# Tail of the routed experts: per-group completion marks for the last choice, separate output buffers for the last four pairs, and merged final stores

A Trainium2 kernel in raw Bass, reviewed for correctness before it was run.

## The reference

~~~python
import numpy as np
import jax
import jax.numpy as jnp
def _softmax(x, axis=-1):
    return jax.nn.softmax(x, axis=axis)
def _gelu(x):
    return jax.nn.gelu(x, approximate=True)
def _silu(x):
    return jax.nn.silu(x)
def _sigmoid(x):
    return jax.nn.sigmoid(x)
def _layernorm(x, axis=-1, eps=1e-05):
    m = jnp.mean(x, axis=axis, keepdims=True)
    v = jnp.var(x, axis=axis, keepdims=True)
    return (x - m) / jnp.sqrt(v + eps)
def _scatter_add(tgt, idx, src, axis=0):
    return tgt.at[idx].add(src)
def _segment_sum(src, seg, n):
    return jax.ops.segment_sum(src, seg, n)
kernel_name = 'mk_adaln_d1_jaxref_r8_71baa8'
def setup_inputs(seed: int=0):
    np.random.seed(seed)
    _w = jnp.asarray
    def _L0_attn_setup():
        import jax, jax.numpy as jnp
        import numpy as np
        HIDDEN = 256
        KEY = 256
        EPS = 1e-05
        key = jax.random.key(seed)
        k1, k2, k3 = jax.random.split(key, 3)
        B, S = (4, 256)
        x = jax.random.normal(k1, (B, S, HIDDEN), dtype=jnp.float32)
        bq = 1.0 / np.sqrt(HIDDEN)
        qkv = jax.random.uniform(k2, (HIDDEN, KEY * 3), minval=-bq, maxval=bq, dtype=jnp.float32)
        bo = 1.0 / np.sqrt(KEY)
        o_proj = jax.random.uniform(k3, (KEY, HIDDEN), minval=-bo, maxval=bo, dtype=jnp.float32)
        gamma = jnp.ones((HIDDEN,), dtype=jnp.float32)
        beta = jnp.zeros((HIDDEN,), dtype=jnp.float32)
        return {'x': x, 'qkv': qkv, 'o_proj': o_proj, 'gamma': gamma, 'beta': beta}
    _L0_attn_in = _L0_attn_setup()
    def _L0_ffn_setup():
        import jax, jax.numpy as jnp
        import numpy as np
        TOP_K = 4
        key = jax.random.key(seed)
        ks = jax.random.split(key, 8)
        B, S, D, E, H, HS = (2, 256, 256, 16, 128, 512)
        scaled = lambda k, shape, fan: jax.random.normal(k, shape, jnp.float32) * fan ** (-0.5)
        return {'x': jax.random.normal(ks[0], (B, S, D), jnp.float32), 'w_router': scaled(ks[1], (D, E), D), 'we1': scaled(ks[2], (E, D, H), D), 'we3': scaled(ks[3], (E, D, H), D), 'we2': scaled(ks[4], (E, H, D), H), 'ws1': scaled(ks[5], (D, HS), D), 'ws3': scaled(ks[6], (D, HS), D), 'ws2': scaled(ks[7], (HS, D), HS)}
    _L0_ffn_in = _L0_ffn_setup()
    _L0_c = _w((lambda *s: np.random.randn(*s).astype(np.float32) * 0.05)(2, 256))
    _L0_wmod = _w((lambda *s: np.random.randn(*s).astype(np.float32) * 0.05)(256, 6 * 256) * 256 ** (-0.5))
    _d = {'L0_attn_x': _L0_attn_in['x'], 'L0_attn_qkv': _L0_attn_in['qkv'], 'L0_attn_o_proj': _L0_attn_in['o_proj'], 'L0_attn_gamma': _L0_attn_in['gamma'], 'L0_attn_beta': _L0_attn_in['beta'], 'L0_ffn_w_router': _L0_ffn_in['w_router'], 'L0_ffn_we1': _L0_ffn_in['we1'], 'L0_ffn_we3': _L0_ffn_in['we3'], 'L0_ffn_we2': _L0_ffn_in['we2'], 'L0_ffn_ws1': _L0_ffn_in['ws1'], 'L0_ffn_ws3': _L0_ffn_in['ws3'], 'L0_ffn_ws2': _L0_ffn_in['ws2'], 'L0_c': _L0_c, 'L0_wmod': _L0_wmod}
    _x0 = _d['L0_attn_x']
    _d['L0_attn_x'] = jax.random.normal(jax.random.fold_in(jax.random.key(seed), 1), (2, 1024, 256), dtype=_x0.dtype)
    del _x0
    return _d
def reference(L0_attn_x, L0_attn_qkv, L0_attn_o_proj, L0_attn_gamma, L0_attn_beta, L0_ffn_w_router, L0_ffn_we1, L0_ffn_we3, L0_ffn_we2, L0_ffn_ws1, L0_ffn_ws3, L0_ffn_ws2, L0_c, L0_wmod):
    def _L0_attn_ref(x, qkv, o_proj, gamma, beta):
        import jax, jax.numpy as jnp
        import numpy as np
        HIDDEN = 256
        KEY = 256
        EPS = 1e-05
        residual = x
        mu = jnp.mean(x, axis=-1, keepdims=True)
        var = jnp.mean((x - mu) ** 2, axis=-1, keepdims=True)
        x_norm = (x - mu) / jnp.sqrt(var + EPS) * gamma + beta
        q = x_norm @ qkv[:, :KEY]
        k = x_norm @ qkv[:, KEY:2 * KEY]
        v = x_norm @ qkv[:, 2 * KEY:]
        scale = 1.0 / jnp.sqrt(jnp.float32(KEY))
        scores = jnp.einsum('bsk,btk->bst', q, k) * scale
        S_len = x.shape[1]
        causal = jnp.tril(jnp.ones((S_len, S_len), dtype=bool))
        scores = jnp.where(causal[None], scores, -jnp.inf)
        attn = jax.nn.softmax(scores, axis=-1)
        out = attn @ v
        out = out @ o_proj
        return out + residual
    def _L0_ffn_ref(x, w_router, we1, we3, we2, ws1, ws3, ws2):
        import jax, jax.numpy as jnp
        import numpy as np
        TOP_K = 4
        B, S, D = x.shape
        T = B * S
        E = w_router.shape[1]
        xt = x.reshape(T, D)
        probs = jax.nn.softmax(xt @ w_router, axis=-1)
        top_w, top_i = jax.lax.top_k(probs, TOP_K)
        top_w = top_w / jnp.sum(top_w, axis=-1, keepdims=True)
        cw = jnp.zeros((T, E), xt.dtype).at[jnp.arange(T)[:, None], top_i].add(top_w)
        g = jax.nn.silu(jnp.einsum('td,edh->teh', xt, we1)) * jnp.einsum('td,edh->teh', xt, we3)
        g = g * cw[:, :, None]
        moe_out = jnp.einsum('teh,ehd->td', g, we2)
        shared = jax.nn.silu(xt @ ws1) * (xt @ ws3) @ ws2
        k = TOP_K
        out = shared / (k + 1) + moe_out * (k / (k + 1))
        return out.reshape(B, S, D)
    x = L0_attn_x
    mod = (_silu(L0_c) @ L0_wmod).reshape(L0_c.shape[0], 6, 1, -1)
    sa, ca, ga, sb, cb, gb = (mod[:, 0], mod[:, 1], mod[:, 2], mod[:, 3], mod[:, 4], mod[:, 5])
    ga = (2 * (ga >= 0) - 1) * jnp.maximum(jnp.abs(ga), 0.25)
    gb = (2 * (gb >= 0) - 1) * jnp.maximum(jnp.abs(gb), 0.25)
    h = _layernorm(x, axis=-1) * (1 + ca) + sa
    x = x + ga * _L0_attn_ref(h, L0_attn_qkv, L0_attn_o_proj, L0_attn_gamma, L0_attn_beta)
    h = _layernorm(x, axis=-1) * (1 + cb) + sb
    x = x + gb * _L0_ffn_ref(h, L0_ffn_w_router, L0_ffn_we1, L0_ffn_we3, L0_ffn_we2, L0_ffn_ws1, L0_ffn_ws3, L0_ffn_ws2)
    return x
_drawn_inputs = setup_inputs
def setup_inputs(seed=0):
    import zlib
    import numpy as np
    out = dict(_drawn_inputs(seed))
    spreads = {'L0_attn_gamma': (1.0, 0.6), 'L0_attn_beta': (0.0, 0.8)}
    factors = {'L0_attn_qkv': 5.127,
     'L0_attn_o_proj': 5.288,
     'L0_ffn_w_router': 3.585,
     'L0_ffn_we1': 3.366,
     'L0_ffn_we3': 3.273,
     'L0_ffn_we2': 3.227,
     'L0_ffn_ws1': 7.321,
     'L0_ffn_ws3': 6.899,
     'L0_ffn_ws2': 6.845}
    for name, (base, spread) in spreads.items():
        noise = np.random.default_rng([zlib.crc32(name.encode()), seed]).standard_normal(out[name].shape)
        drawn = base * np.exp(spread * noise) if base else spread * noise
        out[name] = jnp.asarray(drawn.astype(out[name].dtype))
    for name, factor in factors.items():
        out[name] = (out[name] * factor).astype(out[name].dtype)
    return out
~~~

## The kernel before

This version passed the check below.

Parts that the change does not touch are left out, as marked.

~~~python
from contextlib import ExitStack
import concourse.bass as bass
from concourse import mybir
F32 = mybir.dt.float32
F32R = mybir.dt.float32r
I32 = mybir.dt.int32
U32 = mybir.dt.uint32
ALU = mybir.AluOpType
ACT = mybir.ActivationFunctionType
AX = mybir.AxisListType
PE_ENGINE, SP_ENGINE, DVE_ENGINE = mybir.EngineType.PE, mybir.EngineType.SP, mybir.EngineType.DVE
P = 128
D = 256
DC = D // P
B, S = 2, 1024
T = B * S
NT = S // P
TILES = B * NT
E = 16
TOPK = 4
H = 128
HS = 512
SH = HS // H
EX = SH + E
TB = 512
NB = T // TB
BT = TB // P
EPS = 1e-5
BANK = 512
MASKED = -1e30
GATE_FLOOR = 0.25
WX = 3 * D
# ... lines 33 to 37 left out
FIRST = -5
LAST = TILES
KEY_SLOTS = NT + 2
ROW = D + 2 * E
CAP = T
XG_ROWS = E * CAP + P
NTL = (T * TOPK - E) // P + E + 1
NPAIR = NTL // 2
UNITS_SH = NB * SH
RING = 4
Y_ROWS = T * (TOPK + 1) + 2 * RING * P
LOADS = ((7, 12), (0, 4), (4, 7), (12, 16))
LOAD_OF = {e: n for n, (first, end) in enumerate(LOADS) for e in range(first, end)}
def tiles_of(n):
    return range(1 if n == NPAIR - 1 else 2)
def loads_of(n):
    return sum(len(tiles_of(m)) for m in range(n % RING, n + 1, RING))
def products(n):
    return sum(1 + len(tiles_of(m)) for m in range(n + 1))
OWN = 6
RINGED = NPAIR - OWN
def own_loads():
    return sum(len(tiles_of(n)) for n in range(RINGED, NPAIR))
OWN_BEHIND = {5 + 3 * m: RINGED + m for m in range(OWN)}
def kept(n):
    return sum(len(tiles_of(m)) for m in range(n + 1))
TAIL = 3
ADDED_AHEAD = {NPAIR - 3: NB - 1, NPAIR - 2: 0, NPAIR - 1: 1}
def slot_of(t):
    return t if t < KEY_SLOTS else t - KEY_SLOTS
def key_runs(first, end):
    runs = []
    for t in range(first, end):
        if runs and slot_of(t) == runs[-1][1] + runs[-1][2]:
            runs[-1][2] += 1
        else:
            runs.append([t - first, slot_of(t), 1])
    return runs
def units_of(t):
    row, i = divmod(t, NT)
    first = row * UNITS + (i if i < BT else BT + 2 * (i - BT))
    return [(first + n // BT, n, min(BT, i + 1 - n)) for n in range(0, i + 1, BT)]
UNITS = BT + 2 * (NT - BT)
PT_RING = 3
def tile_of_unit(u):
    row, v = divmod(u, UNITS)
    return row * NT + (v if v < BT else BT + (v - BT) // 2)
NG = TILES // BT
SENDS = {9: 4, 10: 4, 11: 4, 12: 4, 13: 4, 14: 4, 15: 4, 16: 4}
RANKED_AT = (7, 11, 15)
RESIDUAL_BY_VECTOR = 12
def norms_of(s):
    if s < 0:
        ahead = [[(n, t)] for n, t in ((1, s + 5), (2, s + 4)) if t >= 0]
        return ahead[::-1] if s == -3 else ahead
    later = ((1, s + 4), (2, s + 3)) if s > 0 else ()
    group = [(n, t) for n, t in (*later, (3, s - 2)) if 0 <= t < TILES]
    return [group] if group else []
POWERS = {}
for _group in (g for s in range(FIRST, LAST + 2) for g in norms_of(s)):
# ... lines 98 to 102 left out
UNITS_FIRST = 12
QUERY_FIRST = {1: 3, 2: 3, 3: 1}
def adaln_block(nc, x, qkv, o_proj, gamma, beta, w_router, we1, we3, we2, ws1, ws3, ws2, c_in, wmod, out):
    xg = nc.dram_tensor("xg_rows", (XG_ROWS, ROW), F32, kind="Internal").ap()
    yb = nc.dram_tensor("y_rows", (Y_ROWS, D), F32, kind="Internal").ap()
    ctx = ExitStack()
    with ctx:
        def sem(name):
            return ctx.enter_context(nc.semaphore(name))
        ORIGIN = (nc.sbuf_base + 31) // 32 * 32
        A, Bq, C, X1, HR = 0, 15360, 32768, 40960, 45056
        MISC = 49664
# ... lines 115 to 139 left out
        SCR = A + 13824
# ... lines 141 to 167 left out
        r_g = at("r_g", C + 5632, [P, 2, 2, H])
        x1 = at("x1", X1, [P, TILES, D])
        hrow = at("hrow", HR, [P, TILES, ROW])
        hrow_i = hrow[:].bitcast(I32)
        empty = at("empty", HR + (TILES - 1) * ROW, [P, ROW])
        xs = at("xs", HR, [P, RING, 2, ROW])
        xs_own = [at(f"xs_own{n}", where, [P, ROW]) for n, where in enumerate(
            (C + 2560, C + 6144, C + 6144 + ROW, C + 6144 + 2 * ROW,
             *range(Bq + 15360, Bq + 15360 + 7 * ROW, ROW)))]
        y_sb = at("y_sb", HR + RING * 2 * ROW, [P, RING, 2, D])
        y_in = [at(f"y_in{k}", where, [P, TILES, D]) for k, where in enumerate(
            (A + 6144, A + 6144 + TILES * D, Bq + 3072, Bq + 3072 + TILES * D))]
        mod_cols = sb("mod_cols", [P, B, 2, DC])
        gate_b = sb("gate_b", [P, B, D])
        ident = sb("ident", [P, P])
        ident_r = sb("ident_r", [P, P], F32R)
        MARKS = free[0]
        mask_r = sb("mask_r", [P, P], F32R)
        first_of = at("first_of", MARKS, [P, 1, NPAIR])
        sent_all = at("sent_all", MARKS + 40, [P, TOPK, RING])
        passed = at("passed", MARKS + 56, [P, TOPK, RING])
        marks = at("marks", MARKS + 72, [P, TOPK, RING], I32)
        earlier = sb("earlier", [P, P])
        ones = sb("ones", [P, P])
        tb = at("tb", free[0], [P, 8, E])
        aside = at("aside", free[0] + 8 * E, [P, 2, NTL])
        dest = aside[:, 1, :].bitcast(I32)
        h2f = sb("h2f", [P, 2, DC, P])
        wr = sb("wr", [P, DC, E])
        cols = sb("cols", [P, 4, DC])
        silu_c = sb("silu_c", [P, B, DC])
# ... lines 199 to 205 left out
        shift = sb("shift", [P, 3, 4])
        negmax = sb("negmax", [P, 4])
        rowsum = sb("rowsum", [P, 4])
        rinv = sb("rinv", [P, 4])
        tok_at = sb("tok_at", [P, TILES])
        region = sb("region", [P, E])
        steps = sb("steps", [P, E])
        lane = sb("lane", [P, 1])
        slot_u = sb("slot_u", [P, TILES, TOPK], I32)
        carry = sb("carry", [P, 2, E])
        lg = sb("lg", [P, 2, BT, E])
        top8 = sb("top8", [P, BT, 8])
        ends = at("ends", free[0], [P, NPAIR, 2, 2])
        above = sb("above", [P, BT, E])
        chosen = sb("chosen", [P, BT, E])
        nth = sb("nth", [P, BT, E])
        picked = sb("picked", [P, BT, E])
        cw = sb("cw", [P, BT, E])
        in_group = sb("in_group", [P, E, 1])
        reset_e = sb("reset_e", [P, BT, E])
        need = sb("need", [P, BT, 1])
        total = sb("total", [P, BT, 1])
        over = at("over", free[0], [P, E, E])
        matched = sb("matched", [P, TOPK, BT * E])
        tv = sb("tv", [P, 10])
        spare = sb("spare", [P, NTL])
# ... lines 232 to 235 left out
        KS = KEY_SLOTS * P
        V_HI, Q_HI, V_LO, Q_LO = 0, KEY_SLOTS * D, KEY_SLOTS * D + 2 * D, 2 * KEY_SLOTS * D + 2 * D
# ... lines 238 to 256 left out
        ps = ctx.enter_context(nc.psum_tensor("ps", [P, 8, BANK], F32))
# ... lines 258 to 264 left out
        LG_AT, RANK_AT, COUNT_AT = D, D + 4 * E, D + 8 * E
# ... lines 266 to 317 left out
        out_t = out.rearrange("b (i p) d -> (b i) p d", p=P)
        def load_routed(eng, first, end, sem_):
            for c in range(DC):
                rows = slice(c * P, (c + 1) * P)
                for w, to in ((we1, w1_at(c)), (we3, w3_at(c))):
                    eng.dma_start(w_raw_r[:, first:end, to:to + H],
                                  w[first:end, rows, :].rearrange("e p h -> p e h")).then_inc(sem_, 16)
            eng.dma_start(w_raw_r[:, first:end, W2:WX], we2[first:end].rearrange("e p d -> p e d")).then_inc(sem_, 16)
        def rows_of(n):
            if n < RINGED:
                return [xs[:, n % RING, i, :] for i in tiles_of(n)]
            return [xs_own[2 * (n - RINGED) + i][:] for i in tiles_of(n)]
        def rows_loaded(eng, n):
            if n < RINGED:
                eng.wait_ge(s_xs[n % RING], 16 * loads_of(n))
            else:
                eng.wait_ge(s_own, 16 * own_loads())
        def whole(b):
            return [m[:, b * BT:(b + 1) * BT, :] for m in y_in]
        block = ctx.enter_context(nc.Block())
        @block.sync
        def _(sp):
            with nc.allow_non_contiguous_dma(reason="small column loads"):
                sp.dma_start(cols[:, 2:2 + B, :], c_in.rearrange("b (c p) -> p b c", p=P)).then_inc(s_ld_c, 16)
            def token_tile(t):
                done(sp, "resid", t - 4)
                sp.dma_start(x_in[:, t % 4, :], x_t[t // NT, t % NT]).then_inc(s_x[t % 4], 16)
# ... lines 345 to 382 left out
            sp.wait_ge(s_gb, 1)
            for n, (first, end) in enumerate(LOADS):
                if n == 1:
                    done(sp, "vq", TILES - 1)
                if n == 2:
                    done(sp, "pT", B * UNITS - 1)
                if n == 3:
                    done(sp, "pv", TILES - 1)
                load_routed(sp, first, end, s_ld_w[n])
            sp.wait_ge(s_places, 3)
            place = [nc.alloc_register(SP_ENGINE, f"place{n}") for n in range(16)]
            sp.wait_ge(s_marks, 1)
            counts = [[sp.value_load(marks[0:1, k, r:r + 1], min_val=32, max_val=16 * loads_of(NPAIR - RING + r))
                       for r in range(RING)] for k in range(TOPK)]
            own_place = [nc.alloc_register(SP_ENGINE, f"own_place{n}") for n in range(2)]
            def load_rows(n, of, loaded):
                for i in tiles_of(n):
                    row = sp.snap(of[i], min_val=0, max_val=XG_ROWS - P)
                    sp.dma_start(rows_of(n)[i], xg[bass.ds(row, P), :]).then_inc(loaded, 16)
            for n in range(RINGED):
                if n % 8 == 0:
                    sp.load(place, places[0:1, 2 * n:2 * n + 16])
                if n == 0:
                    sp.wait_ge(s_sent, 16 * TILES * TOPK)
                if n >= RING:
                    sp.wait_ge(s_rxlo, n - RING + 1)
                load_rows(n, place[2 * (n % 8):2 * (n % 8) + 2], s_xs[n % RING])
                if n in OWN_BEHIND:
                    m = OWN_BEHIND[n]
                    sp.load(own_place, places[0:1, 2 * m:2 * m + 2])
                    if m == RINGED:
                        sp.wait_ge(s_y, UNITS_FIRST)
                        sp.wait_ge(s_shared, UNITS_FIRST // SH)
                    load_rows(m, own_place, s_own)
            for k in range(TOPK):
                for r in range(RING):
                    sp.wait_ge(s_back[r], counts[k][r])
                for b in (3, 0, 1, 2):
                    first = (1 + k) * T + b * TB
                    sp.dma_start(whole(b)[k], yb[first:first + TB, :].rearrange("(p t) d -> p t d", t=BT)
                                 ).then_inc(s_yin[max(k, 1) - 1][b], 16)
            for b in range(NB - 1):
                sp.wait_ge(s_done, b + 1)
                for t in range(b * BT, (b + 1) * BT):
                    sp.dma_start(out_t[t], x1[:, t, :]).then_inc(s_out, 16)
            for i in range(2):
                sp.wait_ge(s_done, NB + i)
                for t in range((2 * NB - 2 + i) * BT // 2, (2 * NB - 1 + i) * BT // 2):
                    sp.dma_start(out_t[t], x1[:, t, :]).then_inc(s_out, 16)
            for r in range(RING):
                sp.wait_ge(s_back[r], 16 * loads_of(NPAIR - RING + r))
            sp.wait_ge(s_out, 16 * TILES)
        @block.gpsimd
        def _(pool):
            nc.gpsimd.memset(eps[:], EPS).then_inc(s_eps, 1)
            nc.gpsimd.memset(ident[:], 1.0).then_inc(s_const, 1)
            nc.gpsimd.memset(mask_raw[:], 0.0).then_inc(s_const, 1)
            nc.gpsimd.memset(minus_half[:], -0.5).then_inc(s_const, 1)
            pool.wait_ge(s_const, 3)
            pool.wait_ge(s_eps, 1)
            nc.gpsimd.affine_select(out=ident[:], in_=ident[:], compare_op=ALU.is_equal, fill=0.0, base=0,
# ... lines 444 to 447 left out
            def router_constants():
                nc.gpsimd.memset(ones[:], 1.0).then_inc(s_ones2, 1)
                nc.gpsimd.memset(earlier[:], 1.0).then_inc(s_ones2, 1)
                nc.gpsimd.memset(carry[:], 0.0).then_inc(s_ones2, 1)
                nc.gpsimd.memset(reset_e[:], 1.0).then_inc(s_ones2, 1)
                pool.wait_ge(s_ones2, 4)
# ... lines 454 to 456 left out
                nc.gpsimd.iota(tok_at[:].rearrange("p (b t) -> p b t", t=BT), pattern=[[TB, NB], [1, BT]], base=0,
                               channel_multiplier=BT,
                               allow_small_or_imprecise_dtypes=True).then_inc(s_ones2, 1)
                nc.gpsimd.iota(region[:], pattern=[[CAP, E]], base=0, channel_multiplier=0,
                               allow_small_or_imprecise_dtypes=True).then_inc(s_ones2, 1)
                nc.gpsimd.iota(steps[:], pattern=[[P, E]], base=0, channel_multiplier=0,
                               allow_small_or_imprecise_dtypes=True).then_inc(s_ones2, 1)
                nc.gpsimd.iota(spare[:], pattern=[[0, NTL // (2 * RING)], [P, 2 * RING]], base=T * (TOPK + 1),
                               channel_multiplier=1, allow_small_or_imprecise_dtypes=True).then_inc(s_ones2, 1)
                nc.gpsimd.iota(lane[:], pattern=[[0, 1]], base=0, channel_multiplier=1,
                               allow_small_or_imprecise_dtypes=True).then_inc(s_ones2, 1)
            READ_BY = {1: "h", 2: "xn", 3: "z2"}
            def inverse_std(group):
# ... lines 470 to 474 left out
                wide = (P, len(group))
                nc.gpsimd.tensor_tensor(v, mv[:, norms, j, 1], eps[:].broadcast_to(wide), ALU.add).then_inc(s_veps, 1)
                pool.wait_ge(s_veps, count)
                for n, t in group:
                    done(pool, READ_BY[n], t - 4)
                nc.gpsimd.tensor_tensor(r, v, minus_half[:].broadcast_to(wide), ALU.pow).then_inc(s_rstd, 1)
            def mean_shift(n, t):
                j = place_of(n, t)
# ... lines 483 to 496 left out
            def send(count):
                for n in range(sent[0], sent[0] + count):
# ... lines 499 to 504 left out
                    nc.gpsimd.indirect_dma_start(
                        out=xg, out_offset=bass.IndirectOffsetOnAxis(ap=slot_u[:, t, k:k + 1].bitcast(U32), axis=0),
                        in_=hrow[:, t, :], in_offset=None).then_inc(s_sent, 16)
                sent[0] += count
            for s in range(FIRST, LAST + 2):
# ... lines 510 to 523 left out
            done(pool, "scores", TILES - 1)
            nc.gpsimd.iota(first_of[:, 0, :].rearrange("p (r n) -> p r n", r=RING),
                           pattern=[[2, RING], [2 * RING, NPAIR // RING]], base=0, channel_multiplier=0,
                           allow_small_or_imprecise_dtypes=True).then_inc(s_mark_const, 1)
            for r in range(RING):
                nc.gpsimd.memset(sent_all[:, :, r:r + 1], 16.0 * loads_of(NPAIR - RING + r)).then_inc(s_mark_const, 1)
            send(TILES * TOPK - sent[0])
            for n in range(NPAIR):
                r = n % RING
                pool.wait_ge(s_ry, n + 1)
                for i in tiles_of(n):
                    nc.gpsimd.indirect_dma_start(
                        out=yb, out_offset=bass.IndirectOffsetOnAxis(ap=dest[:, 2 * n + i:2 * n + i + 1].bitcast(U32), axis=0),
                        in_=y_sb[:, r, i, :], in_offset=None).then_inc(s_back[r], 16)
        @block.scalar
        def _(act):
            def load_modulation(n):
                act.dma_start(wmod_sb[:, :, 2 * n * D:2 * (n + 1) * D],
                              wmod[:, 2 * n * D:2 * (n + 1) * D].rearrange("(c p) n -> p c n", p=P)
                              ).then_inc(s_ld_wmod[n], 16)
            tables = [0]
            def load_table(func):
                act.wait_ge(s_eps, 1)
# ... lines 547 to 557 left out
            act.wait_ge(s_const, 5)
            nc.scalar.activation(ident_r[:], ident[:], ACT.Copy).then_inc(s_constr, 1)
            nc.scalar.activation(mask_r[:], mask_raw[:], ACT.Copy).then_inc(s_constr, 1)
            act.wait_ge(s_wt_mm, 1)
            nc.scalar.activation(wT_sb[:, 0, :, :], ps[:, 6, :].rearrange("p (k c) -> p k c", k=DC), ACT.Copy
# ... lines 563 to 573 left out
            def wvo_split(b):
                act.wait_ge(s_wvf, b + 1)
                nc.scalar.activation(wvo_hi[:, b, :, :], wT_sb[:, b, :, :], ACT.Copy).then_inc(s_wvo_hi, 1)
            def gate_a_copy():
                act.wait_ge(s_ga_mm, 2)
                nc.scalar.activation(mod_a[:, 1, 2 * D:3 * D], ps[:, 3, 0:D], ACT.Copy).then_inc(s_ga_raw, 1)
            def gate_b_copy():
                act.wait_ge(s_gb_mm, 2)
                nc.scalar.activation(gate_b[:], ps[:, 5, :].rearrange("p (b d) -> p b d", b=B), ACT.Copy
                                     ).then_inc(s_gb_raw, 1)
            def split_shared(e):
                act.wait_ge(s_ld_s, 5 * 16)
                act.wait_ge(s_wvo_lo, B)
                nc.scalar.activation(w_hi_s[:, e, 0:W2], w_raw_s[:, e, 0:W2], ACT.Copy).then_inc(s_whi_s, 1)
            def split_routed(e):
                act.wait_ge(s_ld_w[LOAD_OF[e]], 5 * 16)
                done(act, "pv", TILES - 1)
                nc.scalar.activation(w_hi_r[:, e, :], w_raw_r[:, e, :], ACT.Copy).then_inc(s_whi_r, 1)
            def silu_step(n):
                bank, whole = unit(n)
# ... lines 594 to 626 left out
            def norm2_rows(t):
                done(act, "h2T", t + 1)
                nc.scalar.activation(hrow[:, t, 0:D], ps[:, Y0, D:2 * D], ACT.Copy).then_inc(tl["h2row"], 1)
            def norm1_rows(t):
                done(act, "shift2", t)
# ... lines 632 to 635 left out
            for s in range(FIRST, LAST + 1):
# ... lines 637 to 646 left out
                if 0 <= t < TILES:
                    for u, first, n in units_of(t):
# ... lines 649 to 651 left out
                        nc.scalar.activation(pT_hi[:, u % PT_RING, 0:n * P], ps[:, X0 + u % 2, 0:n * P],
                                             ACT.Copy).then_inc(tl["pthi"], 1)
                if s == LAST:
                    router_exp(NG - 2)
# ... lines 656 to 689 left out
                if 0 <= t < TILES:
                    if t in QUERY_FIRST:
                        act.wait_ge(s_q, t)
                        done(act, "scores", t - 2)
                        nc.scalar.activation(q_of(Q_HI, t), ps[:, Y1, D:2 * D], ACT.Copy).then_inc(s_qhi, 1)
                    done(act, "vq", t)
                    done(act, "scores", t - 2)
                    if t >= KEY_SLOTS:
                        done(act, "pv", NT - 1)
                    if t in QUERY_FIRST:
                        nc.scalar.activation(v_of(V_HI, t), ps[:, QUERY_FIRST[t], 0:D], ACT.Copy).then_inc(tl["vqhi"], 1)
                    else:
                        nc.scalar.activation(vq(V_HI, Q_HI, t), ps[:, Y1, :].rearrange("p (two x) -> p two x", two=2),
                                             ACT.Copy).then_inc(tl["vqhi"], 1)
                if s == -1:
                    gate_a_copy()
# ... lines 706 to 739 left out
            def x_hi(n):
                act.wait_ge(s_rxT, n + 1)
                nc.scalar.activation(xT_hi[:, n % 2].rearrange("p i c t -> p (i c t)"), ps[:, 6 + n % 2, :], ACT.Copy
                                     ).then_inc(s_rxhi, 1)
            def g_rows_hi(n):
                act.wait_ge(s_rgT, n + 1)
                nc.scalar.activation(gT_hi[:, n % 2].rearrange("p i t -> p (i t)"), ps[:, 2 + n % 2, 0:2 * P],
                                     ACT.Copy).then_inc(s_rghi, 1)
            def silu_rows(n):
                act.wait_ge(s_rgu, n + 1)
                nc.scalar.activation(r_silu[:, n % 2], ps[:, n % 2, :].rearrange("p (i w) -> p i w", i=2)[:, :, 0:H],
                                     ACT.Silu).then_inc(s_rsilu, 1)
            def y_rows(n):
                r = n % RING
                act.wait_ge(s_rdown, n + 1)
                if n >= RING:
                    act.wait_ge(s_back[r], 16 * loads_of(n - RING))
                nc.scalar.activation(y_sb[:, r].rearrange("p i d -> p (i d)"), ps[:, 4 + n % 2, :], ACT.Copy
                                     ).then_inc(s_ry, 1)
            silu_step(UNITS_FIRST)
            x_hi(0)
            for n in range(NPAIR + 2):
                if n < NPAIR:
                    silu_rows(n)
                if n == 0:
                    x_hi(1)
                if n + 2 < NPAIR:
                    x_hi(n + 2)
                if 0 <= n - 1 < NPAIR:
                    g_rows_hi(n - 1)
                if 0 <= n - 2:
# ... lines 771 to 774 left out
        def _(dve):
# ... lines 776 to 875 left out
            def link(ins):
                chain[0] += 1
                ins.then_inc(s_rt, 1)
            def settle():
                dve.wait_ge(s_rt, chain[0])
            full = (P, BT, E)
# ... lines 882 to 891 left out
            def route_choose(g):
# ... lines 893 to 906 left out
                link(nc.vector.tensor_tensor_scan(flat(nth), flat(reset_e), flat(chosen), 0.0, ALU.mult, ALU.add))
                settle()
                link(nc.vector.tensor_scalar(need[:], need[:], -1.0, float(TOPK), ALU.mult, ALU.add))
                settle()
                link(nc.vector.tensor_tensor(nth[:], nth[:], need[:].broadcast_to(full), ALU.is_le))
                settle()
                link(nc.vector.tensor_tensor(chosen[:], chosen[:], nth[:], ALU.mult))
                settle()
                nc.vector.tensor_tensor(chosen[:], chosen[:], above[:], ALU.add).then_inc(s_chosen, 1)
            def route_count(g):
                dve.wait_ge(s_chosen, g + 1)
                link(nc.vector.tensor_tensor_scan(flat(nth), flat(reset_e), flat(chosen), 0.0, ALU.mult, ALU.add))
                link(nc.vector.tensor_reduce(in_group[:], chosen[:].rearrange("p t e -> p e t"), AX.X, ALU.add))
                settle()
                link(nc.vector.tensor_tensor(picked[:], nth[:], chosen[:], ALU.mult))
                nc.vector.tensor_tensor(carry[:, (g + 1) % 2, :], carry[:, g % 2, :], in_group[:, :, 0], ALU.add
                                        ).then_inc(s_carry, 1)
                dve.wait_ge(s_carry, g + 1)
            def rank_read(g):
                dve.wait_ge(s_rank_mm, g + 1)
                if g < NG - 1:
                    done(dve, "pv", RANKED_AT[g])
                src = ps[:, Y1, RANK_AT:RANK_AT + BT * E] if g == NG - 1 else pv_side(RANKED_AT[g], RANK_AT, BT * E)
                nc.vector.tensor_tensor(above[:], src.rearrange("p (t e) -> p t e", e=E),
                                        region[:].rearrange("p (t e) -> p t e", t=1).broadcast_to(full), ALU.add
                                        ).then_inc(s_rank_read, 1)
            def route_slots(g):
                tiles = slice(g * BT, (g + 1) * BT)
                def end_of(m, i):
                    return m[:, tiles, D:ROW].rearrange("p t (e two) -> p t e two", two=2)[:, :, :, i]
                link(nc.vector.scalar_tensor_tensor(
                    out=end_of(hrow_i, 0), in0=nth[:], scalar=float(T),
# ... lines 939 to 958 left out
            def route_places():
                count, tiles_of, upto, from_, past, own, a1, a2 = (tb[:, n, :] for n in range(8))
                dve.wait_ge(s_rank_mm, NG)
                dve.wait_ge(s_slots, NG)
                link(nc.vector.tensor_copy(count, ps[:, Y1, COUNT_AT:COUNT_AT + E]))
                settle()
# ... lines 965 to 987 left out
                link(nc.vector.tensor_scalar(tv[:, 3:4], lane[:], tv[:, 1:2], float(P), ALU.subtract, ALU.mult))
                link(nc.vector.tensor_scalar(tv[:, 4:5], tv[:, 2:3], float(P), None, ALU.subtract))
                link(nc.vector.tensor_scalar(tv[:, 6:7], tv[:, 0:1], float(E - 1), None, ALU.min))
                settle()
                link(nc.vector.tensor_tensor(tv[:, 4:5], tv[:, 3:4], tv[:, 4:5], ALU.min))
                link(nc.vector.tensor_scalar(tv[:, 7:8], tv[:, 6:7], 2.0, float(D), ALU.mult, ALU.add))
                settle()
                link(nc.vector.tensor_scalar(tv[:, 4:5], tv[:, 4:5], 0.0, None, ALU.max))
                settle()
                link(nc.vector.scalar_tensor_tensor(out=tv[:, 5:6], in0=tv[:, 0:1], scalar=float(CAP), in1=tv[:, 4:5],
                                                    op0=ALU.mult, op1=ALU.add))
                nc.vector.tensor_tensor(tv[:, 8:9], tv[:, 3:4], tv[:, 4:5], ALU.subtract).then_inc(s_tv, 1)
            def route_marks():
                last = tb[:, 2, E - TOPK:E].rearrange("p (k n) -> p k n", n=1)
                dve.wait_ge(s_mark_const, 1 + RING)
                begun = over[:].rearrange("p a b -> p (a b)")[:, 0:TOPK * NPAIR]
                link(nc.vector.tensor_tensor(begun.rearrange("p (k n) -> p k n", k=TOPK),
                                             last.broadcast_to((P, TOPK, NPAIR)),
                                             first_of[:].broadcast_to((P, TOPK, NPAIR)), ALU.is_gt))
                settle()
                link(nc.vector.tensor_reduce(passed[:], begun.rearrange("p (k r n) -> p k r n", k=TOPK, r=RING), AX.X,
                                             ALU.add))
                settle()
                nc.vector.scalar_tensor_tensor(out=marks[:], in0=passed[:], scalar=32.0, in1=sent_all[:],
                                               op0=ALU.mult, op1=ALU.min).then_inc(s_marks, 1)
            def route_tables():
                def column(n, first=0, end=P):
                    return ps[first:end, Y0, n * NTL:(n + 1) * NTL]
                dve.wait_ge(s_places_mm, 1)
                for m in range(3):
                    nc.vector.tensor_copy(places[0:1, m * NTL:(m + 1) * NTL], column(m, 0, 1)).then_inc(s_places, 1)
                link(nc.vector.tensor_scalar(aside[:, 0, :], column(3), lane[:], None, ALU.is_gt))
                link(nc.vector.tensor_scalar(aside[:, 1, :], column(4), lane[:], None, ALU.is_le))
                settle()
                link(nc.vector.tensor_tensor(aside[:, 0, :], aside[:, 0, :], aside[:, 1, :], ALU.max))
                settle()
                link(nc.vector.tensor_tensor(aside[:, 0, :], aside[:, 0, :], spare[:], ALU.mult))
                settle()
# ... lines 1026 to 1059 left out
            def add_place(b, k):
                y = whole(b)
                dve.wait_ge(s_yin[k - 1][b], 32 if k == 1 else 16)
                if k > 1:
                    summed()
# ... lines 1065 to 1081 left out
            def last_rows(i):
                j = 2 * NB - 2 + i
                mine = x1[:, j * BT // 2:(j + 1) * BT // 2, :]
                dve.wait_ge(s_gated, 2 * (NB - 1) + i + 1)
                nc.vector.tensor_tensor(mine, mine, gated[:, (1 - i) * BT // 2:(2 - i) * BT // 2, :], ALU.add
                                        ).then_inc(s_done, 1)
# ... lines 1088 to 1151 left out
            for s in range(0, LAST + 1):
# ... lines 1153 to 1160 left out
                if 0 <= t < TILES:
                    done(dve, "scores", t)
                    done(dve, "exp", t - 4)
                    nc.vector.tensor_reduce(negmax[:, t % 4:t % 4 + 1], score_banks(t), AX.X, ALU.max,
                                            negate=True).then_inc(tl["negmax"], 1)
                if s == LAST:
                    g_step(0)
# ... lines 1168 to 1189 left out
                if 0 <= t < TILES:
# ... lines 1191 to 1197 left out
                    nc.vector.scalar_tensor_tensor(out=x1[:, t, :], in0=pv_out(t),
                                                   scalar=rinv[:, t % 4:t % 4 + 1], in1=x1[:, t, :],
                                                   op0=ALU.mult, op1=ALU.add).then_inc(tl["x1"], 1)
                if RESIDUAL_BY_VECTOR <= c < TILES:
                    residual_scaled(c)
# ... lines 1203 to 1257 left out
            COLUMNS = 16
            column_at = [nc.alloc_register(DVE_ENGINE, f"column{n}") for n in range(COLUMNS)]
            def keep_ends(n):
# ... lines 1261 to 1265 left out
                for i in tiles_of(n):
                    col = dve.snap(column_at[(2 * n + i) % COLUMNS], min_val=D, max_val=ROW - 2)
                    nc.vector.tensor_scalar(ends[:, n, i, :].bitcast(I32),
                                            rows_of(n)[i][:, bass.ds(col, 2)].bitcast(I32),
                                            0, None, ALU.bitwise_or).then_inc(s_kept, 1)
            def x_lo_rows(n):
                keep_ends(n)
# ... lines 1273 to 1327 left out
        def _(pe):
# ... lines 1329 to 1401 left out
            def logits(t, to):
# ... lines 1403 to 1405 left out
                for c in range(DC):
                    last = nc.tensor.matmul(to, h2f[:, t % 2, c, :], wr[:, c, :], start=(c == 0), stop=(c == DC - 1))
                return last
            def rank(g, to):
                pe.wait_ge(s_chosen, g + 1)
                pe.wait_ge(s_ones2, 11)
                if g > 0:
                    pe.wait_ge(s_carry, g)
                by_tile = to.rearrange("p (t e) -> p t e", e=E)
                nc.tensor.matmul(to, earlier[:], chosen[:].rearrange("p t e -> p (t e)"), start=True, stop=False)
                for t in range(BT - 1):
                    nc.tensor.matmul(by_tile[:, t + 1:, :], ones[:],
                                     chosen[:, t:t + 1, :].broadcast_to((P, BT - 1 - t, E)), start=False, stop=False,
                                     skip_group_check=True)
                nc.tensor.matmul(by_tile, ones[:], carry[:, g % 2:g % 2 + 1, :].broadcast_to((P, BT, E)),
                                 start=False, stop=True).then_inc(s_rank_mm, 1)
            def tile_places():
                pe.wait_ge(s_carry, NG)
                nc.tensor.matmul(ps[:, Y1, COUNT_AT:COUNT_AT + E], ones[:], carry[:, NG % 2, :], start=True, stop=True)
            def tile_values():
                pe.wait_ge(s_tv, 1)
                for n, what in enumerate((5, 7, 6, 8, 2)):
                    last = nc.tensor.matmul(ps[:, Y0, n * NTL:(n + 1) * NTL], tv[:, what:what + 1].broadcast_to((P, P)),
                                            ident[:, 0:NTL], start=True, stop=True)
                last.then_inc(s_places_mm, 1)
            def gate_up(n):
                b, e = divmod(n, SH)
                pe.wait_ge(s_wlo_s, min(e, n) + 1)
# ... lines 1434 to 1459 left out
            def place_sum(k, first):
                if k == 0:
                    pe.wait_ge(s_sum, list(ADDED_AHEAD.values()).index(NB - 1) + 1)
                else:
                    pe.wait_ge(s_yin[k - 1][NB - 1], 16)
                for j in range(BT):
                    nc.tensor.matmul(ps[:, 4 + j // 2, j % 2 * D:(j % 2 + 1) * D], ident[:],
                                     y_in[k][:, (NB - 1) * BT + j, :], start=(first and j % 2 == 0), stop=False,
                                     skip_group_check=True)
            for s in range(FIRST, LAST + 1):
# ... lines 1470 to 1534 left out
                if 0 <= t < TILES:
# ... lines 1536 to 1559 left out
                    else:
                        queries()
                        values(Y1).then_inc(tl["vq"], 1)
                if s == LAST:
                    gate_up(1)
# ... lines 1565 to 1619 left out
            HELD = 24
            expert = [nc.alloc_register(PE_ENGINE, f"expert{n}") for n in range(2 * HELD)]
            def load_experts(first, end, to):
                pe.load(expert[2 * to:2 * (to + end - first)], places[0:1, 2 * NTL + 2 * first:2 * NTL + 2 * end])
            def experts_of(n):
                return [pe.snap(expert[2 * (n % HELD) + i], min_val=0, max_val=E - 1) for i in range(2)]
            def row(w, e, first, end):
                return w[:, bass.ds(e, 1), first:end].rearrange("p a w -> p (a w)")
            def rows_back(n):
# ... lines 1629 to 1688 left out
            gate_up(UNITS_FIRST + 1)
            pe.wait_ge(s_ry, NPAIR)
            place_sum(0, True)
            place_sum(2, False)
# ... lines 1693 to 1700 left out
_INS = ['L0_attn_x', 'L0_attn_qkv', 'L0_attn_o_proj', 'L0_attn_gamma', 'L0_attn_beta', 'L0_ffn_w_router',
        'L0_ffn_we1', 'L0_ffn_we3', 'L0_ffn_we2', 'L0_ffn_ws1', 'L0_ffn_ws3', 'L0_ffn_ws2', 'L0_c', 'L0_wmod']
_OUTS = [((B, S, D), 'float32')]
def kernel(**inputs):
# ... lines 1705 to 1710 left out
    for name in _INS:
        a = _np.ascontiguousarray(inputs[name])
        arrays[f"in_{name}_dram"] = a
        args.append(nc.dram_tensor(f"in_{name}_dram", a.shape, _mybir.dt.from_np(a.dtype), kind="ExternalInput").ap())
    for i, (shape, dtype) in enumerate(_OUTS):
        dt = _mybir.dt.from_np(_np.dtype(dtype))
        args.append(nc.dram_tensor(f"out_{i}_dram", shape, dt, kind="ExternalOutput").ap())
# ... lines 1718 to 1721 left out
~~~

## The change

The change shortens the end of the MoE phase. The fourth choice of each token group is read back as soon as the tiles holding that group's rows of the last expert are done, using extra completion marks computed from per-group running counts kept in `carry`. The last four pairs write their results into `y_own`, laid over the now idle `xs` ring, so ScalarE no longer waits for earlier scatters to drain. The last two output halves are each stored with one DMA instead of two.

~~~diff
--- before.py
+++ after.py
@@ -61,8 +61,15 @@
 OWN_BEHIND = {5 + 3 * m: RINGED + m for m in range(OWN)}
 def kept(n):
     return sum(len(tiles_of(m)) for m in range(n + 1))
 TAIL = 3
+NG = TILES // BT
+GROUP_OF = list(range(NB))
+ENDS = TOPK + NG - 1
+def end_of_place(k, b):
+    if k < TOPK - 1 or GROUP_OF[b] == NG - 1:
+        return k
+    return TOPK + GROUP_OF[b]
 ADDED_AHEAD = {NPAIR - 3: NB - 1, NPAIR - 2: 0, NPAIR - 1: 1}
 def slot_of(t):
     return t if t < KEY_SLOTS else t - KEY_SLOTS
 def key_runs(first, end):
@@ -81,9 +88,8 @@
 PT_RING = 3
 def tile_of_unit(u):
     row, v = divmod(u, UNITS)
     return row * NT + (v if v < BT else BT + (v - BT) // 2)
-NG = TILES // BT
 SENDS = {9: 4, 10: 4, 11: 4, 12: 4, 13: 4, 14: 4, 15: 4, 16: 4}
 RANKED_AT = (7, 11, 15)
 RESIDUAL_BY_VECTOR = 12
 def norms_of(s):
@@ -174,8 +180,9 @@
         xs_own = [at(f"xs_own{n}", where, [P, ROW]) for n, where in enumerate(
             (C + 2560, C + 6144, C + 6144 + ROW, C + 6144 + 2 * ROW,
              *range(Bq + 15360, Bq + 15360 + 7 * ROW, ROW)))]
         y_sb = at("y_sb", HR + RING * 2 * ROW, [P, RING, 2, D])
+        y_own = at("y_own", HR, [P, RING, 2, D])
         y_in = [at(f"y_in{k}", where, [P, TILES, D]) for k, where in enumerate(
             (A + 6144, A + 6144 + TILES * D, Bq + 3072, Bq + 3072 + TILES * D))]
         mod_cols = sb("mod_cols", [P, B, 2, DC])
         gate_b = sb("gate_b", [P, B, D])
@@ -183,11 +190,12 @@
         ident_r = sb("ident_r", [P, P], F32R)
         MARKS = free[0]
         mask_r = sb("mask_r", [P, P], F32R)
         first_of = at("first_of", MARKS, [P, 1, NPAIR])
-        sent_all = at("sent_all", MARKS + 40, [P, TOPK, RING])
-        passed = at("passed", MARKS + 56, [P, TOPK, RING])
-        marks = at("marks", MARKS + 72, [P, TOPK, RING], I32)
+        sent_all = at("sent_all", MARKS + 40, [P, 1, RING])
+        passed = at("passed", MARKS + 48, [P, ENDS, RING])
+        marks = at("marks", MARKS + 80, [P, ENDS, RING], I32)
+        last_tile = at("last_tile", MARKS + 112, [P, ENDS, 1])
         earlier = sb("earlier", [P, P])
         ones = sb("ones", [P, P])
         tb = at("tb", free[0], [P, 8, E])
         aside = at("aside", free[0] + 8 * E, [P, 2, NTL])
@@ -211,9 +219,9 @@
         region = sb("region", [P, E])
         steps = sb("steps", [P, E])
         lane = sb("lane", [P, 1])
         slot_u = sb("slot_u", [P, TILES, TOPK], I32)
-        carry = sb("carry", [P, 2, E])
+        carry = sb("carry", [P, NG + 1, E])
         lg = sb("lg", [P, 2, BT, E])
         top8 = sb("top8", [P, BT, 8])
         ends = at("ends", free[0], [P, NPAIR, 2, 2])
         above = sb("above", [P, BT, E])
@@ -331,8 +339,12 @@
             if n < RINGED:
                 eng.wait_ge(s_xs[n % RING], 16 * loads_of(n))
             else:
                 eng.wait_ge(s_own, 16 * own_loads())
+        def y_of(n):
+            if n < NPAIR - RING:
+                return y_sb[:, n % RING]
+            return y_own[:, n - (NPAIR - RING)]
         def whole(b):
             return [m[:, b * BT:(b + 1) * BT, :] for m in y_in]
         block = ctx.enter_context(nc.Block())
         @block.sync
@@ -392,9 +404,9 @@
             sp.wait_ge(s_places, 3)
             place = [nc.alloc_register(SP_ENGINE, f"place{n}") for n in range(16)]
             sp.wait_ge(s_marks, 1)
             counts = [[sp.value_load(marks[0:1, k, r:r + 1], min_val=32, max_val=16 * loads_of(NPAIR - RING + r))
-                       for r in range(RING)] for k in range(TOPK)]
+                       for r in range(RING)] for k in range(ENDS)]
             own_place = [nc.alloc_register(SP_ENGINE, f"own_place{n}") for n in range(2)]
             def load_rows(n, of, loaded):
                 for i in tiles_of(n):
                     row = sp.snap(of[i], min_val=0, max_val=XG_ROWS - P)
@@ -414,11 +426,12 @@
                         sp.wait_ge(s_y, UNITS_FIRST)
                         sp.wait_ge(s_shared, UNITS_FIRST // SH)
                     load_rows(m, own_place, s_own)
             for k in range(TOPK):
-                for r in range(RING):
-                    sp.wait_ge(s_back[r], counts[k][r])
-                for b in (3, 0, 1, 2):
+                for b in (3, 0, 1, 2) if k < TOPK - 1 else range(NB):
+                    if b == 3 or k == TOPK - 1:
+                        for r in range(RING):
+                            sp.wait_ge(s_back[r], counts[end_of_place(k, b)][r])
                     first = (1 + k) * T + b * TB
                     sp.dma_start(whole(b)[k], yb[first:first + TB, :].rearrange("(p t) d -> p t d", t=BT)
                                  ).then_inc(s_yin[max(k, 1) - 1][b], 16)
             for b in range(NB - 1):
@@ -426,13 +439,13 @@
                 for t in range(b * BT, (b + 1) * BT):
                     sp.dma_start(out_t[t], x1[:, t, :]).then_inc(s_out, 16)
             for i in range(2):
                 sp.wait_ge(s_done, NB + i)
-                for t in range((2 * NB - 2 + i) * BT // 2, (2 * NB - 1 + i) * BT // 2):
-                    sp.dma_start(out_t[t], x1[:, t, :]).then_inc(s_out, 16)
+                two = slice((2 * NB - 2 + i) * BT // 2, (2 * NB - 1 + i) * BT // 2)
+                sp.dma_start(out_t[two].rearrange("t p d -> p t d"), x1[:, two, :]).then_inc(s_out, 16)
             for r in range(RING):
                 sp.wait_ge(s_back[r], 16 * loads_of(NPAIR - RING + r))
-            sp.wait_ge(s_out, 16 * TILES)
+            sp.wait_ge(s_out, 16 * (TILES - 2))
         @block.gpsimd
         def _(pool):
             nc.gpsimd.memset(eps[:], EPS).then_inc(s_eps, 1)
             nc.gpsimd.memset(ident[:], 1.0).then_inc(s_const, 1)
@@ -533,9 +546,9 @@
                 pool.wait_ge(s_ry, n + 1)
                 for i in tiles_of(n):
                     nc.gpsimd.indirect_dma_start(
                         out=yb, out_offset=bass.IndirectOffsetOnAxis(ap=dest[:, 2 * n + i:2 * n + i + 1].bitcast(U32), axis=0),
-                        in_=y_sb[:, r, i, :], in_offset=None).then_inc(s_back[r], 16)
+                        in_=y_of(n)[:, i, :], in_offset=None).then_inc(s_back[r], 16)
         @block.scalar
         def _(act):
             def load_modulation(n):
                 act.dma_start(wmod_sb[:, :, 2 * n * D:2 * (n + 1) * D],
@@ -751,11 +764,11 @@
                                      ACT.Silu).then_inc(s_rsilu, 1)
             def y_rows(n):
                 r = n % RING
                 act.wait_ge(s_rdown, n + 1)
-                if n >= RING:
+                if RING <= n < NPAIR - RING:
                     act.wait_ge(s_back[r], 16 * loads_of(n - RING))
-                nc.scalar.activation(y_sb[:, r].rearrange("p i d -> p (i d)"), ps[:, 4 + n % 2, :], ACT.Copy
+                nc.scalar.activation(y_of(n).rearrange("p i d -> p (i d)"), ps[:, 4 + n % 2, :], ACT.Copy
                                      ).then_inc(s_ry, 1)
             silu_step(UNITS_FIRST)
             x_hi(0)
             for n in range(NPAIR + 2):
@@ -918,9 +931,9 @@
                 link(nc.vector.tensor_tensor_scan(flat(nth), flat(reset_e), flat(chosen), 0.0, ALU.mult, ALU.add))
                 link(nc.vector.tensor_reduce(in_group[:], chosen[:].rearrange("p t e -> p e t"), AX.X, ALU.add))
                 settle()
                 link(nc.vector.tensor_tensor(picked[:], nth[:], chosen[:], ALU.mult))
-                nc.vector.tensor_tensor(carry[:, (g + 1) % 2, :], carry[:, g % 2, :], in_group[:, :, 0], ALU.add
+                nc.vector.tensor_tensor(carry[:, g + 1, :], carry[:, g, :], in_group[:, :, 0], ALU.add
                                         ).then_inc(s_carry, 1)
                 dve.wait_ge(s_carry, g + 1)
             def rank_read(g):
                 dve.wait_ge(s_rank_mm, g + 1)
@@ -997,19 +1010,33 @@
                 link(nc.vector.scalar_tensor_tensor(out=tv[:, 5:6], in0=tv[:, 0:1], scalar=float(CAP), in1=tv[:, 4:5],
                                                     op0=ALU.mult, op1=ALU.add))
                 nc.vector.tensor_tensor(tv[:, 8:9], tv[:, 3:4], tv[:, 4:5], ALU.subtract).then_inc(s_tv, 1)
             def route_marks():
-                last = tb[:, 2, E - TOPK:E].rearrange("p (k n) -> p k n", n=1)
+                so_far = ps[:, Y1, COUNT_AT + E:COUNT_AT + E + NG - 1].rearrange("p (g m) -> p g m", m=1)
+                begun_of = over[:, 0:NG - 1, :]
+                link(nc.vector.tensor_tensor(begun_of, so_far.broadcast_to((P, NG - 1, E)),
+                                             steps[:].rearrange("p (g m) -> p g m", g=1).broadcast_to((P, NG - 1, E)),
+                                             ALU.is_gt))
+                link(nc.vector.tensor_copy(last_tile[:, 0:TOPK, 0], tb[:, 2, E - TOPK:E]))
+                settle()
+                link(nc.vector.tensor_reduce(last_tile[:, TOPK:ENDS, :], begun_of, AX.X, ALU.add))
+                settle()
+                link(nc.vector.tensor_scalar(last_tile[:, TOPK:ENDS, 0], last_tile[:, TOPK:ENDS, 0],
+                                             tb[:, 3, E - 1:E], None, ALU.add))
+                settle()
                 dve.wait_ge(s_mark_const, 1 + RING)
-                begun = over[:].rearrange("p a b -> p (a b)")[:, 0:TOPK * NPAIR]
-                link(nc.vector.tensor_tensor(begun.rearrange("p (k n) -> p k n", k=TOPK),
-                                             last.broadcast_to((P, TOPK, NPAIR)),
-                                             first_of[:].broadcast_to((P, TOPK, NPAIR)), ALU.is_gt))
-                settle()
-                link(nc.vector.tensor_reduce(passed[:], begun.rearrange("p (k r n) -> p k r n", k=TOPK, r=RING), AX.X,
-                                             ALU.add))
-                settle()
-                nc.vector.scalar_tensor_tensor(out=marks[:], in0=passed[:], scalar=32.0, in1=sent_all[:],
+                for first, end in ((0, TOPK), (TOPK, ENDS)):
+                    n = end - first
+                    begun = over[:].rearrange("p a b -> p (a b)")[:, 0:n * NPAIR]
+                    link(nc.vector.tensor_tensor(begun.rearrange("p (k n) -> p k n", k=n),
+                                                 last_tile[:, first:end, :].broadcast_to((P, n, NPAIR)),
+                                                 first_of[:].broadcast_to((P, n, NPAIR)), ALU.is_gt))
+                    settle()
+                    link(nc.vector.tensor_reduce(passed[:, first:end, :],
+                                                 begun.rearrange("p (k r n) -> p k r n", k=n, r=RING), AX.X, ALU.add))
+                    settle()
+                nc.vector.scalar_tensor_tensor(out=marks[:], in0=passed[:], scalar=32.0,
+                                               in1=sent_all[:].broadcast_to((P, ENDS, RING)),
                                                op0=ALU.mult, op1=ALU.min).then_inc(s_marks, 1)
             def route_tables():
                 def column(n, first=0, end=P):
                     return ps[first:end, Y0, n * NTL:(n + 1) * NTL]
@@ -1416,13 +1443,15 @@
                 for t in range(BT - 1):
                     nc.tensor.matmul(by_tile[:, t + 1:, :], ones[:],
                                      chosen[:, t:t + 1, :].broadcast_to((P, BT - 1 - t, E)), start=False, stop=False,
                                      skip_group_check=True)
-                nc.tensor.matmul(by_tile, ones[:], carry[:, g % 2:g % 2 + 1, :].broadcast_to((P, BT, E)),
+                nc.tensor.matmul(by_tile, ones[:], carry[:, g:g + 1, :].broadcast_to((P, BT, E)),
                                  start=False, stop=True).then_inc(s_rank_mm, 1)
             def tile_places():
                 pe.wait_ge(s_carry, NG)
-                nc.tensor.matmul(ps[:, Y1, COUNT_AT:COUNT_AT + E], ones[:], carry[:, NG % 2, :], start=True, stop=True)
+                nc.tensor.matmul(ps[:, Y1, COUNT_AT:COUNT_AT + E], ones[:], carry[:, NG, :], start=True, stop=True)
+                nc.tensor.matmul(ps[:, Y1, COUNT_AT + E:COUNT_AT + E + NG - 1], ones[:],
+                                 carry[:, 1:NG, E - 1:E].rearrange("p g e -> p (g e)"), start=True, stop=True)
             def tile_values():
                 pe.wait_ge(s_tv, 1)
                 for n, what in enumerate((5, 7, 6, 8, 2)):
                     last = nc.tensor.matmul(ps[:, Y0, n * NTL:(n + 1) * NTL], tv[:, what:what + 1].broadcast_to((P, P)),
~~~

## The check

The check is the build for the chip, then a run in the instruction-level simulator with its race detector on. The run must end, and the outputs must be finite and agree with the reference within bounds. The ways it can end:

A. it passes
B. a data race: two accesses to the same memory (SBUF, PSUM or DRAM) that nothing orders, a PSUM bank conflict among them
C. a semaphore race: a wait that different increments can meet, or an increment or clear that is not ordered with a wait and can change what the wait sees
D. deadlock or hang: instructions wait on each other for ever, whether the build finds the cycle, the simulator stops, or the run times out
E. NaN or inf turns up in an output or on the way
F. wrong values: finite, but they differ from the reference by more than the check allows
G. a read of memory that was never written or still holds another tile's data, or an access out of bounds
H. the build refuses the kernel: no space, an operand or instruction that the hardware rules do not allow, or a check of the builder such as low-precision accumulation
I. the chip stops the program with an error

## The review, before the run

**Sizes.** NTL = 80, NPAIR = 40, RINGED = 34, NG = NB = 4, ENDS = 7. `loads_of(36..38)` = 20 and `loads_of(39)` = 19.

**y_own over xs.** `y_own` spans HR..HR+2048. `xs` spans HR..HR+2304 and `y_sb` starts at HR+2304, so `y_own` meets `xs` and not `y_sb`.
- The last `xs` users are pairs 30..33, read by PE transposes and by DVE `keep_ends`.
- `y_rows(36)` waits `s_rdown >= 37`. PE reaches that only after its own transposes and after DVE's work for pair 36, which follows `keep_ends(33)` in DVE order. Safe.
- `gated` has a hidden address. If it lay at HR it would collide with `y_own`.

**Carry and marks.**
- `carry` now has five rows. `route_count(g)` writes row g+1, `rank(g)` reads row g, and Pool clears all rows. Safe.
- The mark buffers end at MARKS+119, inside the 128 words of `mask_r`. `passed`, `marks` and `last_tile` do not overlap.
- Reuse of `over` is separated by `settle()`.
- For expert 15, the sum of `so_far > 128*m` is ceil(count/128). Adding `tb[:, 3, E-1:E]`, the tiles before expert 15, gives the right end, since ranks grow by group.
- Place k uses at most expert 12+k, so the existing marks still hold.

**PSUM.** The new counts sit at columns 400..402 of Y1. `tile_places` precedes the final `s_rank_mm`, so they are written before DVE reads. That read is now later than the old count copy. If Y1 is bank 7, its next writer is the transpose of pair 1, which needs rows that SP loads only after `s_marks`. Plausibly safe, but the bank constants are hidden.

**Final stores.** Three groups of four plus two merged stores make 14, which matches `16 * (TILES - 2)`. The slices are 12:14 and 14:16. Safe.

**Build rules.** SP now holds 28 count registers plus 18 others, while PE already allocates 48. `carry[:, 1:NG, E-1:E].rearrange("p g e -> p (g e)")` merges a size-one inner dimension, so some doubt remains. SBUF grows by 48 words per partition.

**s_back, the least trusted place.** Pool increments `s_back[r]` for pairs r, r+4, ..., r+36.
- Before the change, `y_rows(n)` waited `s_back[r] >= 16 * loads_of(n - RING)` for every n ≥ 4. Pair n's scatter was therefore issued only after pair n-4's had fully landed, and every intermediate total named one set of DMAs.
- The guard is now `if RING <= n < NPAIR - RING`. Pair 36's data no longer reuses pair 32's buffer, but its DMAs still use `s_back[0]`, and the same holds for 37/33, 38/34 and 39/35.
- Pool waits only for `s_ry` before issuing, so pairs 32 and 36 can be in flight on one semaphore.

SP still waits on intermediate totals through `counts[end_of_place(k, b)][r]`.
- Routing needs at least 64 tiles and about 72 on average. With 72, pairs 0..35 have begun, so the final mark is 9*32 = 288 on every ring.
- After pair 28 the semaphore stands at 256. The step to 288 should mean pair 32's two DMAs, yet pair 36's two DMAs also add 32, and any mix of the four can reach 288.
- Any total from 65 to 78 leaves a 288 wait on at least one ring. The 256 waits stay clean, because `y_rows(32)` enforces them before pair 32 is sent.
- No other edge restores the order. The early adds at pairs 37..39 depend only on places 0 and 1, whose marks usually end near pair 31.

The Trainium skill's DMA page warns of exactly this: DMAs in flight on one semaphore can satisfy a wait before the earlier one has landed. The rest of the kernel respects that rule: `s_own` is waited only at its total, and `s_xs`, `s_x` and `s_yin` are split. The consequence would be a read of `yb` rows still being written. A detector should report the ambiguous wait first. If the detector treats one queue's DMAs as ordered, the version passes.

Chances: A 0.25, B 0.11, C 0.50, D 0.02, E 0.01, F 0.03, G 0.02, H 0.05, I 0.01.

Forecast: C

## The result

The version failed with a semaphore race.

~~~text
SemaphoreRace: Pool (I-1938) increments semaphore 219:y_sent0 from 288 to 304 and is not ordered after SP (I-1114)'s wait for it >= 288, which can be met by Pool (I-1910) (incremented it to 272), Pool (I-1913) (incremented it to 288) and also by Pool (I-1913) (incremented it to 288) and this update: on hardware the wait may pass after either.
~~~

## The repair

A later version passed the same check. Against the failing version:

~~~diff
--- before.py
+++ after.py
@@ -538,18 +538,20 @@
             nc.gpsimd.iota(first_of[:, 0, :].rearrange("p (r n) -> p r n", r=RING),
                            pattern=[[2, RING], [2 * RING, NPAIR // RING]], base=0, channel_multiplier=0,
                            allow_small_or_imprecise_dtypes=True).then_inc(s_mark_const, 1)
             for r in range(RING):
                 nc.gpsimd.memset(sent_all[:, :, r:r + 1], 16.0 * loads_of(NPAIR - RING + r)).then_inc(s_mark_const, 1)
             send(TILES * TOPK - sent[0])
             for n in range(NPAIR):
                 r = n % RING
                 pool.wait_ge(s_ry, n + 1)
+                if n >= NPAIR - RING:
+                    pool.wait_ge(s_back[r], 16 * loads_of(n - RING))
                 for i in tiles_of(n):
                     nc.gpsimd.indirect_dma_start(
                         out=yb, out_offset=bass.IndirectOffsetOnAxis(ap=dest[:, 2 * n + i:2 * n + i + 1].bitcast(U32), axis=0),
                         in_=y_of(n)[:, i, :], in_offset=None).then_inc(s_back[r], 16)
         @block.scalar
         def _(act):
             def load_modulation(n):
                 act.dma_start(wmod_sb[:, :, 2 * n * D:2 * (n + 1) * D],
                               wmod[:, 2 * n * D:2 * (n + 1) * D].rearrange("(c p) n -> p c n", p=P)
~~~

## Why

**The lines at fault.** In `y_rows` the change replaced `if n >= RING:` with `if RING <= n < NPAIR - RING:` in front of `act.wait_ge(s_back[r], 16 * loads_of(n - RING))`. With NPAIR = 40 and RING = 4, pairs 36 to 39 lost that wait. Their data went to `y_own`, so the buffer no longer needed the wait. Pool's scatters still ended in `.then_inc(s_back[r], 16)`, on the same four semaphores as before.

The removed wait had a second job. Pool issues pair n after `pool.wait_ge(s_ry, n + 1)`, and `s_ry` came from an `y_rows(n)` that had already seen pair n-4's scatters land. ScalarE thus kept the pairs of one ring in order on `s_back[r]`.

**The arithmetic.** Pairs 0, 4, ..., 32 are nine pairs of two scatters. In issue order they bring ring 0 to 9 × 2 × 16 = 288. The increments to 272 and to 288 (I-1910 and I-1913) are therefore pair 32's two scatters, and 288 to 304 (I-1938) is pair 36's first. The declaration of `y_sent0` is left out above, but the owner, steps and values fit `s_back[0]`.

SP's wait for 288 is `sp.wait_ge(s_back[r], counts[end_of_place(k, b)][r])`. It arises on ring 0 when a mark finds nine pairs begun, that is, when its last tile count lies in 65 to 72. It is meant to say that pair 32 has landed. At 256, one scatter of pair 32 and one of pair 36 also make 288. The tool says this: the wait can be met by I-1910 and I-1913, or by I-1913 and I-1938.

**The repair.** Two lines in Pool's loop do it: `if n >= NPAIR - RING:` and `pool.wait_ge(s_back[r], 16 * loads_of(n - RING))`. For pair 36 this waits for 16 × 18 = 288, and `loads_of(33)` to `loads_of(35)` are also 18. No scatter of a ring's last pair is issued until all earlier scatters of that ring have landed, so 288 again names one set of DMAs.

This is a cure and not a silencing: it adds a real order between the transfers. It puts the wait on the issuer, so ScalarE still evacuates PSUM into `y_own` without waiting on `s_back`. The repair shows no other edit. `carry`'s five rows, the extra matmul in `tile_places`, `route_marks`, `y_own`'s placement and the merged stores are unchanged in the version that passed.

**Not settled.** The message does not say which mark or which group's read SP was waiting for. Intermediate marks existed before the change too, so the new group marks are not the cause by themselves, though they add waits that can be exposed to it. Only ring 0 is reported; that the other rings lost the same guard follows from the code, but whether a wait for 288 arose on them depends on the routing. How much of the saved time the new Pool wait gives back is not shown.

## On a chip

It could do harm: the Trainium skill's page "DMA: Bandwidth & Descriptors" says that with two DMAs in flight on one semaphore, the later one's early engine completions can fill the count before the earlier has landed, and reports stale data from this on trn2. Here SP could read `yb` rows that pair 32's scatter had not yet written, giving wrong values without an error. Whether the timing would bring it about in this kernel is not shown.

## The review in hindsight

The review was right. The deciding step was to ask what the removed ScalarE wait had guaranteed besides the reuse of `y_sb`. It found that "every intermediate total named one set of DMAs", and then counted that the step from 256 to 288 could come from "any mix of the four" scatters of pairs 32 and 36. The tool's 272, 288 and 304 fit that count.

It also separated the exposed waits from the safe ones: the 256 waits stay ordered because `y_rows(32)` still holds the guard. It judged `y_own` over `xs` safe apart from the hidden address of `gated`, closed the fourteen final stores and the mark layout, and the passing version keeps all of them. On the semaphore, its remaining doubt was whether the detector treats DMAs of one queue as ordered; the message shows that it does not take the increments of these scatters on one semaphore as ordered for this wait.

## What to carry to other kernels

When a change gives a stage its own buffer and drops the wait that guarded reuse, list everything else that wait ordered, above all the increments of a semaphore that others wait on at intermediate values. For each wait below a DMA semaphore's final total, name the exact transfers that must make it up, and check that no later transfer on that semaphore can be issued before they land. If one can, make the issuer wait for the earlier total, as the repair here does; issue order on one queue is no substitute.
